# A change to a kernel

A Trainium2 kernel in raw Bass. Each change is traced through the code before it is run; then its result is given, and at the end why.

## The inputs

From the reference program:

~~~python
kernel_name = 'mk_early_fusion_d1_tok_img512_r4_66f2b7'
~~~

The reference program's inputs, by name, type and shape:

~~~text
x: float32 [32, 128, 50, 3]
txt: float32 [32, 128, 128]
L0_tok_W0: float32 [3, 64]
L0_tok_as0: float32 [4, 16]
L0_tok_ad0: float32 [4, 16]
L0_tok_bg0: float32 [64]
L0_tok_R0: float32 [3, 64]
L0_tok_g0: float32 [64]
L0_tok_b0: float32 [64]
L0_tok_W1: float32 [64, 128]
L0_tok_as1: float32 [4, 32]
L0_tok_ad1: float32 [4, 32]
L0_tok_bg1: float32 [128]
L0_tok_R1: float32 [64, 128]
L0_tok_g1: float32 [128]
L0_tok_b1: float32 [128]
L0_tok_W2: float32 [128, 64]
L0_tok_as2: float32 [4, 16]
L0_tok_ad2: float32 [4, 16]
L0_tok_bg2: float32 [64]
L0_tok_R2: float32 [128, 64]
L0_tok_g2: float32 [64]
L0_tok_b2: float32 [64]
L0_tok_fpW: float32 [3200, 128]
L0_tok_fpb: float32 [128]
L0_tok_fng: float32 [128]
L0_tok_fnb: float32 [128]
L0_tok_edge_index: int32 [2, 148]
L0_attn_w_k1: float32 [128, 128]
L0_attn_w_k2: float32 [128, 128]
L0_attn_w_v1: float32 [128, 128]
L0_attn_w_v2: float32 [128, 128]
L0_attn_w_q1: float32 [128, 128]
L0_attn_w_q2: float32 [128, 128]
L0_attn_conv_k_w: float32 [128, 1, 4]
L0_attn_conv_k_b: float32 [128]
L0_attn_conv_v_w: float32 [128, 1, 4]
L0_attn_conv_v_b: float32 [128]
L0_attn_conv_q_w: float32 [128, 1, 4]
L0_attn_conv_q_b: float32 [128]
L0_attn_gate_d_w: float32 [128, 128]
L0_attn_gate_d_b: float32 [128]
L0_attn_gate_lr_w: float32 [128, 128]
L0_attn_gate_lr_b: float32 [128]
L0_attn_gate_m_w: float32 [128, 128]
L0_attn_gate_m_b: float32 [128]
L0_attn_w_out: float32 [128, 128]
L0_attn_mem_w1: float32 [256, 128]
L0_attn_mem_w2: float32 [128, 256]
L0_attn_mom1: float32 [256, 128]
L0_attn_mom2: float32 [128, 256]
L0_ffn_router_w: float32 [8, 128]
L0_ffn_w1: float32 [8, 512, 128]
L0_ffn_b1: float32 [8, 512]
L0_ffn_w2: float32 [8, 128, 512]
L0_ffn_b2: float32 [8, 128]
~~~

## The kernel

This version passes the check below. Parts that the changes do not touch are left out, as marked.

~~~python
import numpy as np
import concourse.bass as bass
from concourse import mybir
from contextlib import ExitStack
G, J, DIN = 4096, 50, 3
HEADS = 4
F0, F1, F2 = 64, 128, 64
P = 128
GH = 2
STEPS = G // (P * GH)
J_EDGES = 2 * (J - 1) + J
CJ = 4
NCH = (J + CJ - 1) // CJ
NCOL = CJ * P
JP = NCH * CJ
# ... lines 16 to 19 left out
NT = [NT0, GH * NCH, NCH]
# ... lines 21 to 23 left out
PAIRS = [(n + 1) // 2 for n in NT]
P0 = [0, PAIRS[0], PAIRS[0] + PAIRS[1]]
NPAIR = sum(PAIRS)
BATCHES = [(n + 3) // 4 for n in NT]
B0 = [0, BATCHES[0], BATCHES[0] + BATCHES[1]]
NBATCH = sum(BATCHES)
SQN = 6
TOK = GH * 2 * P
SQT = TASKS - (NT0 + 1) // 2
SQP = (NT0 + 1) // 2
E, FF = 8, 512
MT = FF // P
# ... lines 36 to 48 left out
def build(nc, A, out):
# ... lines 50 to 52 left out
    with ctx:
# ... lines 54 to 82 left out
        wq1, wq2, mw1, mw2, wout = (const(n) for n in ("wq1", "wq2", "mw1", "mw2", "wout"))
# ... lines 84 to 91 left out
        chain_counts = setup_const("chain")
# ... lines 93 to 112 left out
        S = R[:, 0:NS].rearrange("p (a j r) -> p a j r", a=GH, r=8)
# ... lines 114 to 132 left out
        Xn = x2(y0 + 4096, TOK).rearrange("p (t d) -> p t d", d=P)
        XT, Q1, QD = (x2(y0 + 4096 + k * TOK, TOK) for k in (1, 2, 3))
        RT = XT
# ... lines 136 to 178 left out
        mhalf = sb("mhalf", [P, 1])
        carrier = sb("carrier", [P, 3])
# ... lines 181 to 194 left out
        HD = SQ[:, 0:MT, :]
        banks = ctx.enter_context(nc.psum_tensor("bank", [P, 8, NCOL], fp32))
        bank = [banks[:, i, :] for i in range(8)]
# ... lines 198 to 219 left out
        def pair_out(l, m):
# ... lines 221 to 225 left out
                return X1c[:, CJ * g:CJ * g + CJ, j * P:j * P + 2 * P]
            if l == 1:
                o = m * NCOL
                return X2[:, :, o:o + joints(m) * P]
# ... lines 230 to 236 stand in the diff
            return bank[(1, 2, 6, 7)[k] if l == 1 else (1, 2, 3, 4)[k]]
        c_loaded = sem("c_loaded")
        raw_ok = sem("raw_ok")
        setup_ps = sem("setup_ps")
# ... lines 241 to 277 left out
        h_ok = sem("h_ok")
        xt_ps = sem("xt_ps")
        xt_sb = sem("xt_sb")
        q1_ps = sem("q1_ps")
        q1_sb = sem("q1_sb")
        q2_ps = sem("q2_ps")
# ... lines 284 to 312 left out
        hid_ps = sem("hid_ps")
        hid_sb = sem("hid_sb")
        eo_ps = sem("eo_ps")
        acc_ok = sem("acc_ok")
# ... lines 317 to 333 left out
        def _(sp):
            for primed in (g_use, y_ok, ho_ok, eo_ps, d_ps, acc_ok, hid_sb, t_ok, stored):
# ... lines 336 to 348 left out
            def store(t):
                sp.wait_ge(acc_ok, t * E + E + 1)
# ... lines 351 to 353 left out
            def iteration(s, moe, nxt):
                text(s)
                if nxt:
                    next_pose(s + 1)
                if moe:
                    store(s - 1)
# ... lines 360 to 365 left out
            with sp.If(graph == 0):
                next_pose(0)
                iteration(0, False, True)
                with sp.Fori(1, STEPS - 1) as s:
                    iteration(s, True, True)
                iteration(STEPS - 1, True, False)
                store(STEPS - 1)
            with sp.If(graph != 0):
                with sp.Fori(0, STEPS) as s:
                    step_any(s)
            sp.wait_ge(stored, STEPS * 32 + 1)
        @block.gpsimd
        def _(pool):
            TT = nc.gpsimd.tensor_tensor
            LINKS = 7
            links = [0]
            nc.gpsimd.memset(dX0[:], 0.0)
            nc.gpsimd.memset(mhalf[:], -0.5)
# ... lines 384 to 391 left out
            def link(ins, w):
                links[0] += 1
                ins.then_inc(pool_link, 1)
                pool.wait_ge(pool_link, w * LINKS + links[0])
            def before_memset(k):
                TT(spare[:, k:k + 1], mhalf[:], mhalf[:], ALU.add)
            def scores_0(w):
                links[0] = 0
# ... lines 400 to 435 left out
            def differences_1(s):
                pool.wait_ge(parts_ok, s * 2 + 1)
                pool.wait_ge(x_ok, s * NPAIR + PAIRS[0])
# ... lines 439 to 453 left out
            def iteration(s, nxt):
                differences_1(s)
                if nxt:
                    pool.wait_ge(r_ps, s * NPAIR + P0[1] + 1)
                    scores_0(s + 1)
                    edges_0(s + 1)
                    pool.wait_ge(z_ps, s * TASKS + T0[2] + 9)
                    pose_pads(s + 1)
                query_pads(s)
                if nxt:
                    squares_0(s + 1)
# ... lines 465 to 473 left out
            with pool.If(graph == 0):
# ... lines 475 to 477 left out
                iteration(0, True)
                with pool.Fori(1, STEPS - 1) as s:
                    iteration(s, True)
                iteration(STEPS - 1, False)
            with pool.If(graph != 0):
                scores_0(0)
                edges_0(0)
                with pool.Fori(0, STEPS) as s:
                    step_any(s)
        @block.tensor
        def _(pe):
# ... lines 489 to 512 left out
            def keep_warm(k, b):
                for _ in range(k):
                    mm(b[:], sel1[:, 0, :], sel1[:, 0:4, :].rearrange("p j f -> p (j f)"), start=True, stop=True)
            def neighbours_any(s, l):
# ... lines 517 to 533 left out
                with pe.Fori(0, J) as jp:
# ... lines 535 to 575 left out
            def variance(s, l, i):
                base = T0[l]
                tasks = range(4 * i, min(4 * i + 4, NT[l]))
                if l == 0:
                    pe.wait_ge(sqp_ok, s * SQP + tasks[-1] // 2 + 1)
                    pe.wait_ge(sq_ok, s * SQT + (tasks[-1] + 1) // 2)
                else:
                    pe.wait_ge(sq_ok, s * SQT + NT0 // 2 + base - NT0 + tasks[-1] + 1)
                for n in tasks:
                    q, cols = n % 4, width(l, n)
                    v = V1[:, VR - 1 - i:2 * VR - 1 - i] if l == 1 else V2[:, VR - 2 - 2 * i:2 * VR - 2 - 2 * i]
                    last = mm(bV[32 * q:32 * q + 32, 0:cols], v, SQ[:, n % SQN, 0:cols],
                              start=(i == 0), stop=(n + 4 >= NT[l]), skip_group_check=True)
                last.then_inc(v_ps, 1)
# ... lines 590 to 599 left out
            def variance_rows(s, l):
                pe.wait_ge(vw_sb, s * 3 + l + 1)
                for q in range(CJ):
                    last = nc.tensor.transpose(bank[0][:, q * P:q * P + P], VW[:, q * P:q * P + P], ident)
                last.then_inc(vt_ps, 1)
# ... lines 605 to 625 left out
            def scores(s, l, i):
                pe.wait_ge(x_ok, s * NPAIR + P0[l] + min(2 * i + 2, PAIRS[l]))
# ... lines 628 to 643 left out
            def projection(s, m):
# ... lines 645 to 650 left out
                if m == PAIRS[2] - 1:
# ... lines 652 to 659 left out
            def alpha_parts(s, l, warm):
                pe.wait_ge(exp_ok, s * 3 + l + 1)
                keep_warm(warm, bank[1])
# ... lines 663 to 703 left out
            def own(s, l, n):
                c, gh = task(l, n)
                k, cols = T0[l] + n, joints(c) * P
                o = c * NCOL
                z = bZ[k % 2]
                pe.wait_ge(zs_ok, s * TASKS + k - 1)
                if k - NT0 >= 2:
                    pe.wait_ge(sq_ok, s * SQT + NT0 // 2 + k - NT0 - 1)
                if l == 1:
                    mm(z[:, 0:cols], WR1[64 * gh:64 * gh + 64, :], X1[64 * gh:64 * gh + 64, o:o + cols],
                       start=True, stop=False)
                else:
                    for g in range(GH):
                        mm(z[64 * g:64 * g + 64, 0:cols], WR2[:], X2[:, g, o:o + cols], start=True, stop=False,
                           skip_group_check=True)
            def plus_neighbours(s, l, n, chain):
# ... lines 720 to 722 left out
                ta = TAs[(k - NT0) % (3 if chain else 2)]
                mm(bZ[k % 2][:, 0:cols], (C1 if l == 1 else C2)[:], ta[:, 0:cols],
                   start=False, stop=True, skip_group_check=(l == 2)).then_inc(z_ps, 1)
            def graph_layer(s, l, chain, tail, moe):
                lag = 2 if chain else 1
                for n in range(NT[l] + lag + 1):
                    if n < NT[l] and chain:
                        if l == 2 and n == 1 and tail:
                            added(s - 1, 3)
                        if n == 0:
                            if l == 1:
                                product_d(s, l, 0)
                            alphas_ready(s, l)
# ... lines 736 to 745 stand in the diff
                    if l == 1 and n == 6 and tail:
                        token_logits(s - 1)
                    first = 7 if l == 1 and tail else 4 + lag
                    if n == 7 and l == 1 and tail:
                        pe.wait_ge(lgm_ok, s)
                    done = n - lag - 1
                    if n == first:
                        variance(s, l, 0)
                    elif done > 3 and (done % 4 == 3 or done == NT[l] - 1):
                        variance(s, l, done // 4)
            def token_columns(t, b):
                pe.wait_ge(ho_ok, t + 2)
                columns_of(Xn, b)
            def token_logits(t):
                pe.wait_ge(xt_sb, t * 2 + 2)
# ... lines 761 to 763 left out
            def up(t, e, units=range(MT)):
                for m in units:
                    k = e * MT + m
                    if m >= 2:
                        pe.wait_ge(hid_sb, t * E * MT + k)
                    mm(hidden_bank(e, m), w1[:, k * P:k * P + P], XT2[:], start=True, stop=True).then_inc(hid_ps, 1)
            def down(t, e, units=range(MT)):
                b = bank[expert_bank(e)]
                for m in units:
                    k = e * MT + m
                    pe.wait_ge(hid_sb, t * E * MT + k + 2)
                    for q in range(4):
                        last = mm(b[:, q * P:q * P + P], HD[:, m, q * P:q * P + P], w2[:, k * P:k * P + P],
                                  start=(m == 0 and q == 0), stop=(m == MT - 1), skip_group_check=True)
                if MT - 1 in units:
# ... lines 779 to 784 stand in the diff
                    last = nc.tensor.transpose(bank[5][0:E, q * P:q * P + P], gate[:, q, :], ident)
                last.then_inc(gt_ps, 1)
            def expert_bias(t):
                pe.wait_ge(gt_sb, t + 1)
                for q in range(4):
                    last = mm(bank[5][:, q * P:q * P + P], GT[0:E, q * P:q * P + P], b2, start=True, stop=True)
                last.then_inc(bo_ps, 1)
            def columns_of(xn, b):
                for q in range(4):
                    last = nc.tensor.transpose(b[:, q * P:q * P + P], xn[:, q, :], ident[:])
                last.then_inc(xt_ps, 1)
            def window(w, main, tail, moe):
                t = w - 1
                if main:
                    pe.wait_ge(yt_sb, w * 4 + 4)
                    for n in range(NT0):
                        if n == 2 and tail:
                            pe.wait_ge(hf_ok, t + 1)
                        own_0(w, n)
                        if n % 4 == 1 and n >= 5:
# ... lines 805 to 852 stand in the diff
                        last = mm(bank[0][:, q * P:q * P + P], rs[:, q:q + 1].to_broadcast([P, P]), ident,
                                  start=True, stop=True)
                    last.then_inc(nb_ps, 1)
                if main:
# ... lines 857 to 861 left out
                if moe:
                    up(t - 1, 6)
                    down(t - 1, 6)
# ... lines 865 to 869 left out
                if moe:
                    up(t - 1, 7)
# ... lines 872 to 876 left out
                if moe:
                    down(t - 1, 7, (0, 1))
                if main and tail:
                    if moe:
                        pe.wait_ge(hid_sb, t * E * MT + 1)
                    alpha_parts(w, 1, 0 if moe else 12)
                if moe:
                    down(t - 1, 7, (2, 3))
                if tail and not main:
# ... lines 886 to 890 left out
                    last = mm(bank[5][:, q:q + 1], QS[:, q * P:q * P + P], one[:], start=True, stop=True)
                last.then_inc(ss_ps, 1)
            def experts(t):
                pe.wait_ge(lgm_ok, t + 1)
                for e in range(E):
                    if e == 2:
                        gate_rows(t)
                    up(t, e)
                    if e == 2:
                        expert_bias(t)
# ... lines 901 to 924 stand in the diff
                    if m >= 2 and (m % 2 == 1 or m == PAIRS[1] + 1):
                        scores(s, 1, (m - 2) // 2)
                    if tail and m == 3:
                        up(t, 1, (0, 1))
                    if tail and m == 4:
# ... lines 930 to 935 stand in the diff
                    gate_rows(t)
                    up(t, 2)
                    expert_bias(t)
                    pe.wait_ge(s_sb, s * 2 + 2)
                    down(t, 2)
                    up(t, 3)
# ... lines 942 to 965 stand in the diff
                    if m == 5 and nxt:
                        pe.wait_ge(y_ok, s + 3)
                        pose_rows(s + 1, (0, 1))
                    if m == 7 and nxt:
                        pose_rows(s + 1, (2, 3))
                window(s + 1, nxt, True, tail)
            def step_any(s):
                pe.wait_ge(y_ok, s + 2)
                pose_rows(s, range(4))
                window(s, True, False, False)
                for l in (1, 2):
# ... lines 977 to 979 left out
                    graph_layer(s, l, False, False, False)
                    variance_rows(s, l)
                    rstd_rows(s, l)
                    pe.wait_ge(rp_ok, s * 3 + l + 1)
                    for m in range(PAIRS[l] + 2):
                        if m < PAIRS[l]:
# ... lines 986 to 988 left out
                        if m >= 2 and l == 1 and (m % 2 == 1 or m == PAIRS[l] + 1):
                            scores(s, l, (m - 2) // 2)
                window(s + 1, False, True, False)
                experts(s)
                added(s, 7)
            pe.wait_ge(flag_ok, 1)
            graph = pe.value_load(flag[0:1, 0:1])
            with pe.If(graph == 0):
                pe.wait_ge(y_ok, 2)
# ... lines 998 to 1007 stand in the diff
                with pe.Fori(0, STEPS) as s:
                    step_any(s)
        @block.scalar
        def _(act):
            A_ = nc.scalar.activation
            act.wait_ge(setup_ps, 1)
            A_(W0bd[:], bank[3][:, 0:P], ACT.Copy)
            A_(sel1[:].rearrange("p j f -> p (j f)"), sel1f[:], ACT.Copy)
            A_(sel2[:].rearrange("p j f -> p (j f)"), sel2f[:], ACT.Copy)
            for part in range(3):
                r = slice(VR * part, VR * part + VR)
                A_(oh[r, :], ident[r, r], ACT.Copy)
            A_(one[:], ones[:, 0:1], ACT.Copy)
            A_(identb[:], ident[:], ACT.Copy).then_inc(setup_sb, 1)
            def softmax_any(s, l):
                for again in range(2):
                    with act.Fori(0, J) as jp:
                        if l == 1 and again:
                            A_(XJ[:, 0, :], X1[:, bass.ds(jp * P, P)], ACT.Copy).then_inc(g_xj, 1)
                        if l == 2 and again:
                            A_(XJ, X2[:, :, bass.ds(jp * P, P)], ACT.Copy).then_inc(g_xj, 1)
                        act.wait_ge(ge_in, ((s * 3 + l) * 2 + again) * J + jp + 1)
                        A_(GW, GW, ACT.Exp).then_inc(ge_out, 1)
                        if l and again:
                            act.wait_ge(g_tp, (s * 2 + (l - 1)) * J + jp + 1)
                            for gh in range(GH):
                                A_(AT[:, 0, gh, :], bank[gh][0:AR, :].bitcast(bf16), ACT.Copy)
                            if l == 1:
                                A_(HG[:, 0, :], bank[6][:, 0:P], ACT.Copy)
                                A_(HG[:, 1, :], bank[7][:, 0:P], ACT.Copy).then_inc(g_at, 1)
                            else:
                                A_(HG[:, 0, :], bank[6][:, 0:P], ACT.Copy).then_inc(g_at, 1)
# ... lines 1040 to 1045 left out
            def pose_columns(s, b):
                act.wait_ge(yt_ps, s * 4 + b + 1)
                n = min(4, NCH - 4 * b) * P
                A_(YT[:, 4 * b * P:4 * b * P + n], bank[5 if b % 2 else 0][:, 0:n], ACT.Copy).then_inc(yt_sb, 1)
            def take_0(s, n):
# ... lines 1051 to 1053 left out
                A_(out0(n), z, ACT.Copy).then_inc(zs_ok, 1)
# ... lines 1055 to 1058 left out
            def variance_out(s, l):
                act.wait_ge(v_ps, s * NBATCH + B0[l] + BATCHES[l])
                A_(VW, bV[:], ACT.Copy).then_inc(vw_sb, 1)
            def rstd_out(s, l):
                act.wait_ge(rg_ps, s * 3 + l + 1)
                A_(RP[:], bank[0][0:RR, 0:NCOL // 2].bitcast(bf16), ACT.Copy).then_inc(rp_ok, 1)
            def gelu(s, l, m):
                act.wait_ge(u_ok, s * NPAIR + P0[l] + m + 1)
                dst = pair_out(l, m)
                A_(dst, dst, ACT.Gelu, bias=v(f"b{l}"), scale=v(f"g{l}")).then_inc(x_ok, 1)
            def scores_out(s, l):
                act.wait_ge(sr_ps, s * 2 + l)
                SC = score_rows(l)
                A_(SC[:, 0, :], bank[3][:], ACT.Copy)
                A_(SC[:, 1, :], bank[4][:], ACT.Copy).then_inc(sr_sb, 1)
                act.wait_ge(s_ps, s * 2 + l)
                for gh in range(GH):
                    for h in range(2):
                        last = A_(joint_view(l, 0, gh, h), score_view(l, 0, gh, h), ACT.Copy)
                last.then_inc(s_sb, 1)
            def alphas_out(s, l):
                for k in range(2):
                    act.wait_ge(at_ps, s * 8 + 4 * (l - 1) + k + 1)
                    A_(AT[:, 0, k, :], alpha_bank(l, k)[0:AR, :].bitcast(bf16), ACT.Copy).then_inc(at_act, 1)
            def take_d(s, l, n):
# ... lines 1084 to 1086 left out
                if l == 1:
                    if n >= 2:
                        act.wait_ge(t_ok, s * AGG + k)
                    A_(DR[:, gh, c % 2, 0:cols], bD[:, 0:cols], ACT.Copy).then_inc(d_sb, 1)
                else:
                    if n >= 3:
                        act.wait_ge(t_ok, s * AGG + k - 1)
                    A_(HS[c % 3][:, 0:cols], bD[:, 0:cols], ACT.Copy).then_inc(d_sb, 1)
# ... lines 1095 to 1105 left out
            def graph_layer(s, l, chain, tail):
                lag = 2 if chain else 1
                if chain:
                    take_d(s, l, 0)
                for n in range(NT[l] + lag):
                    if n + 1 < NT[l] and chain:
                        take_d(s, l, n + 1)
                    if n >= lag:
                        square(s, l, n - lag)
                    if l == 1 and n == 5 and tail:
                        token_columns(s - 1)
                    if l == 1 and n == 9 and tail:
                        token_weights(s - 1)
            def token_columns(t):
                act.wait_ge(xt_ps, t * 2 + 2)
                A_(XT2[:], bank[5][:], ACT.Copy).then_inc(xt_sb, 1)
# ... lines 1122 to 1125 left out
            def hidden(t, e, units=range(MT)):
                if 0 in units:
                    act.wait_ge(eo_ps, t * E + e + 1)
                for m in units:
                    k = e * MT + m
                    act.wait_ge(hid_ps, t * E * MT + k + 1)
                    A_(HD[:, m, :], hidden_bank(e, m), ACT.Gelu, bias=vec[:, FB1 + k:FB1 + k + 1]).then_inc(hid_sb, 1)
            def gate_out(t):
                act.wait_ge(gt_ps, t + 1)
                A_(GT[0:E, :], bank[5][0:E, :], ACT.Copy).then_inc(gt_sb, 1)
            def key_squares(t):
                act.wait_ge(qd_ok, t + 1)
                A_(QS, QD, ACT.Square).then_inc(cs_ok, 1)
            def window(w, main, tail, moe):
# ... lines 1140 to 1172 stand in the diff
                if main:
                    scores_out(w, 1)
                if tail:
                    for m in range(2):
                        act.wait_ge(mh_ps, t * 2 + m + 1)
                        A_(MH[:, m, :], bank[5 * m][:], ACT.Tanh, scale=0.5).then_inc(mh_th, 1)
                if moe:
                    hidden(t - 1, 6)
                if main and tail:
                    numerators(w, 1, Fb)
                if tail:
                    act.wait_ge(rt_ps, t + 1)
                    A_(RT, bank[0][:], ACT.Copy, scale=0.5).then_inc(rt_sb, 1)
                if moe:
                    hidden(t - 1, 7)
                if main and tail:
                    alphas_out(w, 1)
                if tail and not main:
                    token_columns(t)
                    token_weights(t)
            def experts(t):
                for e in range(E):
                    if e == 2:
                        gate_out(t)
                    hidden(t, e)
            def iteration(s, moe, nxt):
                t = s - 1
                if moe:
                    act.wait_ge(eo_ps, t * E + 1)
                graph_layer(s, 1, True, moe)
                variance_out(s, 1)
                A_(carrier[:, 2:3], mhalf[:], ACT.Gelu)
                if moe:
                    hidden(t, 0)
                rstd_out(s, 1)
                for m in range(PAIRS[1]):
                    gelu(s, 1, m)
                    if moe and m == 3:
                        hidden(t, 1, (0, 1))
                    if moe and m == 4:
                        hidden(t, 1, (2, 3))
                scores_out(s, 2)
                if moe:
                    gate_out(t)
                    hidden(t, 2)
                numerators(s, 2, Fb)
                if nxt:
                    numerators(s + 1, 0, F0b)
                if moe:
                    hidden(t, 3)
                alphas_out(s, 2)
                if moe:
                    act.wait_ge(eo_ps, t * E + 5)
                graph_layer(s, 2, True, False)
                variance_out(s, 2)
                A_(carrier[:, 2:3], mhalf[:], ACT.Gelu)
                if moe:
                    hidden(t, 4)
                rstd_out(s, 2)
                for m in range(PAIRS[2]):
# ... lines 1233 to 1244 stand in the diff
                window(s, True, False, False)
                for l in (1, 2):
                    if l == 2:
                        scores_out(s, 2)
                    softmax_any(s, l)
                    graph_layer(s, l, False, False)
                    variance_out(s, l)
                    A_(carrier[:, 2:3], mhalf[:], ACT.Gelu)
                    rstd_out(s, l)
                    for m in range(PAIRS[l]):
                        gelu(s, l, m)
                window(s + 1, False, True, False)
# ... lines 1257 to 1260 left out
            with act.If(graph == 0):
                numerators(0, 0, F0b)
                for b in range(4):
                    pose_columns(0, b)
                window(0, True, False, False)
# ... lines 1266 to 1274 stand in the diff
                with act.Fori(0, STEPS) as s:
                    step_any(s)
        @block.vector
        def _(dve):
            TT, TS, STT = nc.vector.tensor_tensor, nc.vector.tensor_scalar, nc.vector.scalar_tensor_tensor
            LINKS, LINKS_ANY = 213, 123
            links, start = [0], [0]
# ... lines 1282 to 1318 left out
            def link(ins):
                links[0] += 1
                ins.then_inc(dve_link, 1)
                dve.wait_ge(dve_link, start[0] + links[0])
# ... lines 1323 to 1412 left out
            def attend_any(s, l):
# ... lines 1414 to 1449 left out
                with dve.Fori(0, J) as jp:
# ... lines 1451 to 1453 left out
                with dve.Fori(0, J) as jp:
# ... lines 1455 to 1461 left out
                if l == 0:
                    nc.vector.memset(GY.rearrange("p g j r -> p (g j r)"), 0.0)
                    dve.drain()
                    with dve.Fori(0, J) as jp:
# ... lines 1466 to 1500 left out
                with dve.Fori(0, J) as jp:
# ... lines 1502 to 1527 left out
            def neighbours(s, l, n, chain):
# ... lines 1529 to 1532 left out
                if not chain:
# ... lines 1534 to 1574 left out
            def normalise(s, l, m):
# ... lines 1576 to 1580 left out
                elif l == 0:
                    dst, b = dst.rearrange("p (j t) -> p j t", t=P), b[:, :, 0:P]
                elif l == 1:
                    b = b[:, :, 0:joints(m) * P]
                elif 2 * m + 1 < NCH:
# ... lines 1586 to 1592 left out
            def moments(srcs):
# ... lines 1594 to 1597 left out
                nc.vector.memset(carrier[:, 1:2], 0.0)
# ... lines 1599 to 1604 left out
            def pose_token(t):
# ... lines 1606 to 1621 left out
                for k in range(4):
                    last = TS(Xn[:, k, :], Hf[:, k, :], mv[:, k, 0:1], rs[:, k:k + 1], ALU.subtract, ALU.mult)
                last.then_inc(h_ok, 1)
            def query_silu(t):
                dve.wait_ge(q1_th, t + 1)
                STT(Q1, QD, 1.0, bank[2][:], ALU.add, ALU.mult).then_inc(q1_sb, 1)
# ... lines 1628 to 1656 left out
            def attention_norm(t):
                for k in range(4):
                    last = TS(Xn[:, k, :], HN[:, k, :], mv[:, k, 0:1], rs[:, k:k + 1], ALU.subtract, ALU.mult)
# ... lines 1660 to 1665 left out
            def top_two(t, part):
                if part == 0:
                    dve.wait_ge(rexp_ok, t + 1)
                    link(nc.vector.tensor_reduce(den4[:], LG[:], mybir.AxisListType.X, ALU.add))
                    link(nc.vector.reciprocal(den4[:], den4[:]))
                    link(TT(PB[:], LG[:], den4[:].unsqueeze(2).to_broadcast([P, 4, 8]), ALU.mult))
                elif part == 1:
                    nc.vector.memset(carrier[:, 1:2], 0.0)
                    for k in range(4):
                        last = nc.vector.max(top[:, k, :], PB[:, k, :])
                    link(last)
                elif part == 2:
                    nc.vector.memset(carrier[:, 1:2], 0.0)
                    for k in range(4):
                        last = nc.vector.max_index(tix[:, k, :], top[:, k, :], PB[:, k, :])
                    link(last)
                elif part == 3:
                    link(nc.vector.tensor_copy(tif[:], tix[:]))
                    link(TT(mx4[:], top[:, :, 0], top[:, :, 1], ALU.add))
                    link(TS(mx4[:], mx4[:], 1e-9, None, ALU.add))
                elif part == 4:
                    link(nc.vector.reciprocal(mx4[:], mx4[:]))
                    link(TT(gw[:], top[:, :, 0:2], mx4[:].unsqueeze(2).to_broadcast([P, 4, 2]), ALU.mult))
                else:
                    i3 = iota8[:].rearrange("p (t e) -> p t e", t=4)
                    for k in range(2):
                        g = gate if k == 0 else gtmp
                        link(TT(g[:], i3, tif[:, :, k:k + 1].to_broadcast([P, 4, 8]), ALU.is_equal))
                        link(TT(g[:], g[:], gw[:, :, k:k + 1].to_broadcast([P, 4, 8]), ALU.mult))
                    TT(gate[:], gate[:], gtmp[:], ALU.add).then_inc(gate_ok, 1)
            def add_expert(t, e):
                if e == 0:
                    dve.wait_ge(gate_ok, t + 1)
                    dve.wait_ge(stored, t * 32 + 1)
                dve.wait_ge(eo_ps, t * E + e + 2)
                dve.wait_ge(acc_ok, t * E + e + 1)
                b = bank[expert_bank(e)]
                for k in range(4):
                    last = STT(Ho[:, k, :], b[:, k * P:k * P + P], gate[:, k, e:e + 1], (Ho if e else HN)[:, k, :],
                               ALU.mult, ALU.add)
                last.then_inc(acc_ok, 1)
            def add_bias(t):
                dve.wait_ge(acc_ok, t * E + 3)
                dve.wait_ge(bo_ps, t + 1)
                hof = Ho[:].rearrange("p t d -> p (t d)")
                link(TT(hof, bank[5][:], hof, ALU.add))
            def window(w, main, tail, moe):
# ... lines 1713 to 1730 stand in the diff
                    key_norms(t)
                if tail:
                    keys(t)
                if main:
                    scores_out(w, 1)
                    if chain[0]:
# ... lines 1737 to 1739 left out
                if main and chain[0]:
# ... lines 1741 to 1743 left out
                if moe:
                    add_expert(t - 1, 6)
                if tail:
                    attention_out(t)
                if main and tail:
                    attention_moments(t)
                if main and chain[0]:
                    alphas_out(w, 1)
                if moe:
                    add_expert(t - 1, 7)
                if tail and not main:
                    attention_moments(t)
                if tail:
                    inverse_std(4)
                if tail and not main:
                    attention_norm(t)
# ... lines 1760 to 1779 stand in the diff
                    exponents_0(s + 1)
                scores_out(s, 2)
                edge_sums(2, S)
                exponents(2, Fb, Mx)
                if moe:
                    add_bias(t)
                alphas(s, 2, Fb, Mx, Al)
# ... lines 1787 to 1795 stand in the diff
                        alphas(s + 1, 0, F0b, M0, Al0, (n // 3,))
# ... lines 1797 to 1809 stand in the diff
                for e in range(E):
                    if e == 2:
                        add_bias(t)
                    add_expert(t, e)
            def step_any(s):
                links[0] = 0
                start[0] = s * LINKS_ANY + FIRST_ANY
                window(s, True, False, False)
                for l in (1, 2):
# ... lines 1819 to 1824 left out
                    for m in range(PAIRS[l]):
                        normalise(s, l, m)
                window(s + 1, False, True, False)
# ... lines 1828 to 1830 left out
            chain = [True]
            dve.wait_ge(flag_ok, 1)
            graph = dve.value_load(flag[0:1, 0:1])
            with dve.If(graph == 0):
                exponents_0(0)
                alphas(0, 0, F0b, M0, Al0)
# ... lines 1837 to 1851 stand in the diff
            with dve.If(graph != 0):
                dve.wait_ge(e0_ok, 1)
                attend_any(0, 0)
                FIRST_ANY = links[0]
                with dve.Fori(0, STEPS) as s:
                    step_any(s)
                    assert links[0] == LINKS_ANY, links[0]
def _layout(i):
# ... lines 1860 to 1865 left out
    x = a["x"].reshape(STEPS, GH, P, J, DIN)
    o["x"] = np.concatenate([x, x[0:1]])
    o["txt"] = a["txt"].reshape(STEPS, GH, P, P)
# ... lines 1869 to 1893 left out
    chain = ((abs(apart) <= 1) & (np.arange(JP) < J)[None]).astype(f)
    o["chain"] = np.broadcast_to(chain.reshape(1, J * JP), (P, J * JP))
# ... lines 1896 to 1924 left out
    o["vec"] = np.concatenate([np.stack(cols, 1), n["b1"].reshape(E * MT, P).T], 1)
    o["rows"] = np.broadcast_to(np.concatenate([t["fpb"], t["fng"], t["fnb"]])[None], (P, 3 * P))
    o["fpW"] = twice(t["fpW"].reshape(J, F2, P).transpose(1, 0, 2).reshape(F2, J * P))
    o["wq1"], o["wq2"], o["wout"] = m["w_q1"].T, m["w_q2"].T, m["w_out"].T
# ... lines 1929 to 1931 left out
    o["w1"] = n["w1"].transpose(2, 0, 1).reshape(P, E * FF)
    o["w2"] = n["w2"].transpose(2, 0, 1).reshape(MT, P, E, P).transpose(1, 2, 0, 3).reshape(P, E * FF)
# ... lines 1934 to 1936 left out
def kernel(**inputs):
# ... lines 1938 to 1945 left out
    out = nc.dram_tensor("out_0", (STEPS, GH, 2, P, P), mybir.dt.float32, kind="ExternalOutput").ap()
    build(nc, aps, out)
    r = _run(nc, [arrays], core_ids=[0])
    return r.results[0]["out_0"].reshape(STEPS * GH, 2 * P, P)
~~~

## The check

Each version is built for the chip and then run in the instruction-level simulator with its race detector on. The run must end, and the outputs must be finite and agree with the reference within bounds. A version can fail by a data race, a semaphore race, a deadlock, NaN or inf, wrong values, a read of memory that it has not written, or a refusal by the build. The simulator fills memory that was never written with NaN and refuses most reads of bytes that still belong to an earlier tile. The race detector takes semaphore waits and drains, with what follows from them, as order. Queue order serves between TensorE's matmuls and transposes, except in the row-tile case below; on another engine it does not order a compute instruction's write after an earlier compute instruction's read, whatever the distance. It also counts as data races, when nothing orders them, two engines on one PSUM bank and 32-partition quadrant, reads included; two matmuls from different row tiles of one tiling mode into one bank and quadrant; and two Pool instructions in which different Q7 cores both read or both write the same 16 partitions, the cores being counted from each operand's start partition. A wait on an engine's compute instruction covers its earlier compute instructions. Most reads of SBUF or PSUM bytes last written under another tensor's name are refused, padding included.

## Change 1, to the kernel above

~~~diff
--- before.py
+++ after.py
@@ -230,7 +230,7 @@
             o, e = 2 * m * NCOL, min(2 * (m + 1) * NCOL, J * P)
             return X1[:, o:e]
         def expert_bank(e):
-            return (3, 4, 6, 7, 3, 3, 4, 3)[e]
+            return (5, 4, 6, 7, 5, 5, 4, 3)[e]
         def hidden_bank(e, m):
             return bank[{1: (0, 5), 5: (6, 7)}.get(e, (1, 2))[m % 2]]
         def alpha_bank(l, k):
@@ -736,10 +736,14 @@
                         spread_alpha(s, l, n)
                         if n + 1 < NT[l]:
                             product_d(s, l, n + 1)
-                    if n == lag and l == 1 and moe:
-                        added(s - 2, 7)
+                        if n == 1:
+                            if l == 1 and moe:
+                                added(s - 2, 7)
+                            own(s, l, 0)
+                            own(s, l, 1)
                     if lag <= n < NT[l] + lag:
-                        own(s, l, n - lag)
+                        if n >= 4 or not chain:
+                            own(s, l, n - lag)
                         plus_neighbours(s, l, n - lag, chain)
                     if l == 1 and n == 4 and tail:
                         token_columns(s - 1, bank[5])
@@ -779,6 +783,8 @@
                     last.then_inc(eo_ps, 1)
             def added(t, e):
                 pe.wait_ge(acc_ok, t * E + e + 2)
+            def hidden_done(t, e):
+                pe.wait_ge(hid_sb, t * E * MT + e * MT + MT + 1)
             def gate_rows(t):
                 pe.wait_ge(gate_ok, t + 1)
                 for q in range(4):
@@ -805,48 +811,50 @@
                             if moe:
                                 keep_warm(2, bank[0])
                             variance(w, 0, n // 4 - 1)
-                        if n == 11 and tail:
-                            pe.wait_ge(h_ok, t + 1)
-                            columns_of(Xn, bank[1])
-                elif tail:
+                    variance(w, 0, BATCHES[0] - 1)
+                    variance_rows(w, 0)
+                if tail:
                     pe.wait_ge(h_ok, t + 1)
                     columns_of(Xn, bank[1])
-                if tail:
                     pe.wait_ge(xt_sb, t * 2 + 1)
                     mm(bank[2][:], wq1[:], XT[:], start=True, stop=True).then_inc(q1_ps, 1)
-                if main:
-                    variance(w, 0, BATCHES[0] - 1)
-                    variance_rows(w, 0)
-                if tail:
-                    pe.wait_ge(q1_sb, t + 1)
-                    mm(bank[1][:], wq2[:], Q1, start=True, stop=True).then_inc(q2_ps, 1)
-                if moe:
-                    up(t - 1, 5)
-                    down(t - 1, 5)
+                if moe:
+                    up(t - 1, 5, (0, 1))
                 if main:
                     if not moe:
                         keep_warm(8, bank[3])
                     rstd_rows(w, 0)
-                    if moe:
-                        keep_warm(3, bank[4])
+                if tail:
+                    pe.wait_ge(q1_sb, t + 1)
+                    mm(bank[1][:], wq2[:], Q1, start=True, stop=True).then_inc(q2_ps, 1)
+                if moe:
+                    up(t - 1, 5, (2, 3))
+                    if not main:
+                        down(t - 1, 5)
+                if main:
                     pe.wait_ge(rp_ok, w * 3 + 1)
                 if tail:
                     pe.wait_ge(q2_sb, t + 1)
                 for m in range(PAIRS[0] + 2) if main else ():
-                    if moe and m in (2, 3):
-                        keep_warm(5 - m, bank[4])
+                    if moe and m == 1:
+                        down(t - 1, 5, (0, 1))
+                        hidden_done(t - 1, 5)
+                    if moe and m == 2:
+                        down(t - 1, 5, (2, 3))
                     if moe and m == PAIRS[0] + 1:
                         keep_warm(4, bank[0])
                     if m < PAIRS[0]:
                         spread_rstd(w, 0, m)
                     if m >= 2 and (m % 2 == 1 or m == PAIRS[0] + 1):
-                        if m == 3 and moe:
-                            added(t - 1, 5)
                         scores(w, 0, (m - 2) // 2)
                     if m == 5 and tail:
+                        if moe:
+                            added(t - 1, 5)
                         key_norms(t)
                 if tail:
                     if not main:
+                        if moe:
+                            added(t - 1, 5)
                         key_norms(t)
                     pe.wait_ge(nr_ok, t + 1)
                     for q in range(4):
@@ -901,24 +909,28 @@
                     if e:
                         added(t, e - 1)
                     down(t, e)
-            def iteration(s, tail, moe, nxt):
+            def layer_1(s, tail, moe):
                 t = s - 1
                 graph_layer(s, 1, True, tail, moe)
                 variance_rows(s, 1)
                 if tail:
                     up(t, 0)
-                    down(t, 0)
+                    down(t, 0, (0, 1))
                 else:
                     keep_warm(18, bank[3])
                 rstd_rows(s, 1)
-                keep_warm(3, bank[4])
+                if tail:
+                    down(t, 0, (2,))
+                    hidden_done(t, 0)
                 pe.wait_ge(rp_ok, s * 3 + 2)
                 for m in range(PAIRS[1] + 2):
+                    if m == 2 and tail:
+                        down(t, 0, (3,))
                     if m in (2, 3):
-                        keep_warm(5 - m, bank[4])
+                        keep_warm(2, bank[4])
                     if m < PAIRS[1]:
                         spread_rstd(s, 1, m)
-                    if tail and m == 2:
+                    if tail and m == 3:
                         added(t, 0)
                     if tail and m == 11:
                         added(t, 1)
@@ -930,6 +942,8 @@
                         up(t, 1, (2, 3))
                     if tail and m == 6:
                         down(t, 1)
+            def layer_2(s, tail, nxt):
+                t = s - 1
                 score_columns(s, 2)
                 product_d(s, 2, 0)
                 if tail:
@@ -942,24 +956,28 @@
                     pe.wait_ge(f_ok, s * 2 + 2)
                     down(t, 3)
                 alpha_parts(s, 2, 2 if tail else 30)
-                graph_layer(s, 2, True, tail, moe)
+                graph_layer(s, 2, True, tail, False)
                 variance_rows(s, 2)
                 if tail:
                     up(t, 4)
-                    down(t, 4)
+                    down(t, 4, (0, 1))
                 else:
                     keep_warm(18, bank[3])
                 rstd_rows(s, 2)
-                keep_warm(3, bank[4])
+                if tail:
+                    down(t, 4, (2,))
+                    hidden_done(t, 4)
                 pe.wait_ge(rp_ok, s * 3 + 3)
                 for m in range(PAIRS[2] + 2):
                     if m == 2:
-                        keep_warm(3, bank[4])
+                        if tail:
+                            down(t, 4, (3,))
+                        keep_warm(2, bank[4])
                     if m == 3:
                         keep_warm(1, bank[0])
                     if m < PAIRS[2]:
                         spread_rstd(s, 2, m)
-                    if tail and m == 2:
+                    if tail and m == 5:
                         added(t, 4)
                     if m >= 2:
                         projection(s, m - 2)
@@ -998,10 +1016,13 @@
                 pose_rows(0, range(4))
                 window(0, True, False, False)
                 alpha_parts(0, 1, 12)
-                iteration(0, False, False, True)
+                layer_1(0, False, False)
+                layer_2(0, False, True)
+                layer_1(1, True, False)
                 with pe.Fori(1, STEPS - 1) as s:
-                    iteration(s, True, True, True)
-                iteration(STEPS - 1, True, True, False)
+                    layer_2(s, True, True)
+                    layer_1(s + 1, True, True)
+                layer_2(STEPS - 1, True, False)
                 added(STEPS - 2, 7)
                 experts(STEPS - 1)
             with pe.If(graph != 0):
@@ -1140,33 +1161,31 @@
                 t = w - 1
                 for n in range(NT0) if main else ():
                     take_0(w, n)
-                    if n == 11 and tail:
-                        act.wait_ge(xt_ps, t * 2 + 1)
-                        A_(XT, bank[1][:], ACT.Copy).then_inc(xt_sb, 1)
-                if tail:
-                    if not main:
-                        act.wait_ge(xt_ps, t * 2 + 1)
-                        A_(XT, bank[1][:], ACT.Copy).then_inc(xt_sb, 1)
+                if main:
+                    variance_out(w, 0)
+                    if not tail:
+                        A_(carrier[:, 2:3], mhalf[:], ACT.Gelu)
+                if tail:
+                    act.wait_ge(xt_ps, t * 2 + 1)
+                    A_(XT, bank[1][:], ACT.Copy).then_inc(xt_sb, 1)
                     act.wait_ge(q1_ps, t + 1)
                     A_(QD, bank[2][:], ACT.Tanh, scale=0.5).then_inc(q1_th, 1)
+                if moe:
+                    hidden(t - 1, 5, (0, 1))
                 if main:
-                    variance_out(w, 0)
+                    rstd_out(w, 0)
                 if tail:
                     act.wait_ge(q2_ps, t + 1)
                     A_(QC[:, :, 3:], bank[1][:].rearrange("p (b t) -> p b t", b=GH), ACT.Copy, scale=0.5)\
                         .then_inc(q2_sb, 1)
-                if main:
-                    A_(carrier[:, 2:3], mhalf[:], ACT.Gelu)
-                if moe:
-                    hidden(t - 1, 5)
-                if main:
-                    rstd_out(w, 0)
+                if moe:
+                    hidden(t - 1, 5, (2, 3))
                 if tail:
                     act.wait_ge(cv_ok, t + 1)
                     A_(QS, QD, ACT.Tanh, scale=0.5).then_inc(qd_th, 1)
                 for m in range(PAIRS[0]) if main else ():
                     gelu(w, 0, m)
-                    if m == 1 and tail:
+                    if m == 2 and tail:
                         key_squares(t)
                 if tail and not main:
                     key_squares(t)
@@ -1233,12 +1252,13 @@
                     gelu(s, 2, m)
                     if m >= 5 and nxt:
                         pose_columns(s + 1, m - 5)
-                if nxt:
-                    pose_columns(s + 1, 2)
-                    pose_columns(s + 1, 3)
-                    if moe:
-                        act.wait_ge(eo_ps, t * E + 6)
-                window(s + 1, nxt, True, moe)
+            def between(w, moe):
+                A_(carrier[:, 2:3], mhalf[:], ACT.Gelu)
+                pose_columns(w, 2)
+                pose_columns(w, 3)
+                if moe:
+                    act.wait_ge(eo_ps, (w - 2) * E + 6)
+                window(w, True, True, moe)
             def step_any(s):
                 for b in range(4):
                     pose_columns(s, b)
@@ -1266,9 +1286,14 @@
                 numerators(0, 1, Fb)
                 alphas_out(0, 1)
                 iteration(0, False, True)
-                with act.Fori(1, STEPS - 1) as s:
+                between(1, False)
+                iteration(1, True, True)
+                with act.Fori(2, STEPS - 1) as s:
+                    between(s, True)
                     iteration(s, True, True)
+                between(STEPS - 1, True)
                 iteration(STEPS - 1, True, False)
+                window(STEPS, False, True, True)
                 experts(STEPS - 1)
             with act.If(graph != 0):
                 softmax_any(0, 0)
@@ -1713,18 +1738,20 @@
                 t = w - 1
                 if tail:
                     pose_token(t)
-                    query_silu(t)
                 if main:
                     rstd(w, 0)
                 if tail:
+                    query_silu(t)
                     convolve(t)
-                if moe:
+                if moe and not main:
                     add_expert(t - 1, 5)
                 for m in range(PAIRS[0]) if main else ():
                     normalise(w, 0, m)
+                    if m == 1 and moe:
+                        add_expert(t - 1, 5)
                     if m == 2 and tail:
                         conv_silu(t)
-                    if m == 5 and tail:
+                    if m == PAIRS[0] - 1 and tail:
                         key_norms(t)
                 if tail and not main:
                     conv_silu(t)
@@ -1760,20 +1787,19 @@
                     logits(t)
             def iteration(s, moe, nxt):
                 t = s - 1
-                links[0] = 0
                 for n in range(NT[1]):
                     neighbours(s, 1, n, True)
                     if moe and n == 1:
                         attention_norm(t)
                     if moe and n == 6:
                         logits(t)
-                    if moe and 10 <= n < 16:
-                        top_two(t, n - 10)
+                    if moe and 10 <= n <= 20 and n % 2 == 0:
+                        top_two(t, (n - 10) // 2)
                 rstd(s, 1)
-                if moe:
-                    add_expert(t, 0)
                 for m in range(PAIRS[1]):
                     normalise(s, 1, m)
+                    if moe and m == 1:
+                        add_expert(t, 0)
                     if moe and m == 8:
                         add_expert(t, 1)
                 if nxt:
@@ -1787,9 +1813,8 @@
                 split_alphas(s, 2)
                 if moe:
                     add_expert(t, 2)
+                    add_expert(t, 3)
                 alphas_out(s, 2)
-                if moe:
-                    add_expert(t, 3)
                 for n in range(NT[2]):
                     neighbours(s, 2, n, True)
                     if nxt and n in (1, 3, 6):
@@ -1797,13 +1822,12 @@
                 if nxt:
                     coordinates(s + 1, 0)
                 rstd(s, 2)
-                if moe:
-                    add_expert(t, 4)
                 for m in range(PAIRS[2]):
                     normalise(s, 2, m)
+                    if moe and m == 1:
+                        add_expert(t, 4)
                     if nxt and m < 4:
                         coordinates_by_parts(m)
-                window(s + 1, nxt, True, moe)
             def experts(t):
                 for part in range(6):
                     top_two(t, part)
@@ -1837,15 +1861,19 @@
                 coordinates(0, 0)
                 coordinates(0, 1)
                 window(0, True, False, False)
-                start[0] += links[0]
                 iteration(0, False, True)
-                first = start[0] + links[0]
-                with dve.Fori(1, STEPS - 1) as s:
-                    start[0] = s * LINKS + (first - LINKS)
+                window(1, True, True, False)
+                iteration(1, True, True)
+                first = links[0]
+                with dve.Fori(2, STEPS - 1) as s:
+                    links[0], start[0] = 0, s * LINKS + (first - 2 * LINKS)
+                    window(s, True, True, True)
                     iteration(s, True, True)
                     assert links[0] == LINKS, links[0]
-                start[0] = first + (STEPS - 2) * LINKS
+                links[0], start[0] = 0, first + (STEPS - 3) * LINKS
+                window(STEPS - 1, True, True, True)
                 iteration(STEPS - 1, True, False)
+                window(STEPS, False, True, True)
                 experts(STEPS - 1)
             chain[0] = False
             links[0], start[0] = 0, 0
~~~

### Trace

1. Hunks in order.
- `expert_bank`: experts 0, 4 and 5 move from bank 3 to bank 5.
- PE `graph_layer`: in chained layers `own(.,0)` and `own(.,1)` are issued at n=1, and `added(s-2,7)` moves there.
- New `hidden_done`, on `hid_sb`.
- PE `window`: token columns come after `variance_rows`; `up`/`down` of expert 5 are split; `added(t-1,5)` goes before `key_norms`.
- PE `iteration` becomes `layer_1` and `layer_2`; `down` of experts 0 and 4 is split; `added(t,0)` moves to m=3 and `added(t,4)` to m=5.
- PE main loop is rotated.
- ACT `window` is reordered; `between` is new; the ACT loop starts at 2.
- DVE `window` and `iteration` are reordered; link counting is rebased; the loop starts at 2.

2. `own` at n=1. Chained lag is 2. At n=1 `own` 0 and 1 go to `bZ[k % 2]`, two different banks. At n=2 and 3 only `plus_neighbours` 0 and 1 run; from n=4 `own(n-2)` runs, so each task gets one `own`. For l=1, n=1, k=NT0+1: `pe.wait_ge(zs_ok, s * TASKS + k - 1)` asks for NT0 takes, all of layer 0. No wait needs a later `plus_neighbours`. For l=2, `added(s - 1, 3)` at n=1 stands before the `own` calls. For l=1, `added(s - 2, 7)` does too. The banks of `bZ` are in lines left out; no cycle appears.

3. `hidden_done`: `hid_sb >= t*32 + e*4 + 5`. With one priming increment that means units 0..3 of e are done. In `layer_1`, ACT's `hidden(t, 0)` precedes `rstd_out`, and PE's `up(t, 0)` precedes the wait. It can be met.

4. Window at a middle trip, w=5, t=4, moe. PE: `variance_rows`, `h_ok`, columns into bank 1, `xt_sb`, q1 into bank 2, `up(3,5,(0,1))`, `rstd_rows`, `q1_sb`, q2 into bank 1, `up(3,5,(2,3))`. ACT: `variance_out`, XT, Tanh of bank 2, `hidden(3,5,(0,1))`, `rstd_out`, q2 copy, `hidden(3,5,(2,3))`, `cv_ok`. DVE: `pose_token`, `rstd`, `query_silu`, `convolve`. Each wait meets an increment issued earlier in this joint order. ACT's `key_squares` after gelu 2 needs `conv_silu`, which DVE runs after normalise 2. No deadlock is seen.

5. Does expert 5 in bank 5 meet `key_norms`, which writes `bank[5][:, q:q + 1]`? With main, `added(t - 1, 5)` stands just before it at m=5; without main likewise. DVE adds expert 5 after normalise 1, which needs only spread 1. Ordered by that `added`.

6. Does expert 4 in bank 5 meet `pose_rows(s + 1, (0, 1))`? ACT reads pose column 1 from bank 5. `added(t, 4)` at m=5 precedes the pose rows at m=5. DVE adds expert 4 after normalise 1, and PE's `down(t, 4, (3,))` at m=2 completes it. Closed.

7. Does expert 0 in bank 5 meet expert 1's hidden? `hidden_bank(1, m)` is bank 0 or bank 5. In `layer_1`, `added(t, 0)` at m=3 comes before `up(t, 1, (0, 1))` in the same trip. Its wait is `acc_ok >= t*8 + 2`, which is primed 1 plus the add of expert 0. The loop path is safe there.

8. DVE links. `start` stays 0 through `iteration(1, True, True)`, so `first = links[0]`. At s=2 `start = 2*213 + first - 426 = first`. STEPS is 16; trips 2..14 are 13, and the tail start is `first + 13*213`. The body is one window plus one iteration, the same two calls as before, so 213 stands. PE: `layer_1(1)`, loop s=1..14 ending with `layer_1(15)`, then `layer_2(15)`. ACT and DVE issue the same windows 1..16. Counts agree.

9. The other caller of `up` and `down` is PE's `experts(t)`, which the diff leaves as it was, while the banks under it changed. Its body: `pe.wait_ge(lgm_ok, t + 1)`; then per e, `up(t, e)`, `if e: added(t, e - 1)`, `down(t, e)`.
- e=0: `up(t,0)` into banks 1, 2; `down(t,0)` writes bank 5 in all 128 partitions and increments `eo_ps`.
- e=1: `up(t,1)` runs before `added(t,0)`. Unit m=0 writes bank 0. Unit m=1 writes bank 5 with `start=True`; `up` waits only `if m >= 2`, and then on `hid_sb`.

10. Who reads bank 5 at that time? DVE `experts` runs six `top_two` parts, then `add_expert(t, 0)`: `dve.wait_ge(eo_ps, t * E + e + 2)`, then `STT(Ho..., b[:, k * P:k * P + P], gate..., HN..., ALU.mult, ALU.add)` with b = bank 5. The only signal of that read is `acc_ok`, and PE waits for it in `added(t,0)`, after `up(t,1)`. Could another wait order it? The last waits before unit 1 are `down(t,0)`'s `hid_sb` waits, raised by ACT's `hidden(t,0)`, which waits on `eo_ps` and `hid_ps`, neither raised by DVE's add. `gate_rows` waits `gate_ok` only at e=2. Nothing orders the write after the read.

11. The write is a TensorE matmul over all of bank 5 and the read is VectorE on the same bank and quadrants. The PSUM page of the Trainium skill says the hardware does not arbitrate two engines on one bank and quadrant, and a guard by semaphore is required. Before the change b was bank 3, which `hidden_bank(1)` does not touch, so the missing wait did no harm. PE may also overwrite the sum before DVE reads it, so values would be wrong as well; unit m=3 writes bank 5 again, also before `added(t,0)`.

12. Is the path reached? In the chained branch `experts(STEPS - 1)` closes the program; in the other branch `step_any` calls `experts(s)` at each step. Both branches run it.

13. The remaining expert pairs in `experts`. At e=2 `gate_rows` and `expert_bias` use bank 5 after the add of expert 0, by `added(t,0)` at e=1. At e=4 and e=5 `down` into bank 5 follows `added(t,3)` and `added(t,4)`; `up(t,5)` into banks 6 and 7 follows `added(t,3)`. Only expert 1's unit 1 (and 3) is exposed.

14. Weighing: the unordered write of bank 5 by `up(t,1)` against the read by `add_expert(t,0)` exists on every schedule, since no wait chain joins them. Wrong values follow from the same fault, but the race detector reports the pair. No build refusal or deadlock was found ahead of it. The forecast is a data race on PSUM bank 5.

Verdict before the run: it fails with a data race (chance of passing: 4 in 100).

### Result

The version failed with a data race.

~~~text
PsumBankConflict: PSUM bank conflict (core 0): DVE READ(bank) and the earlier PE WRITE(bank) both use PSUM bank 5, partitions 0-31, and nothing orders them: the earlier instruction is PE instruction #13939 and engine DVE is only synchronized with PE instructions through #13937.
Prior Instruction I-4991 :  PE Matmult out=[dt.float32@bank_set+2560:[[4096, 128], [1, 512]]] in=[dt.float32@XT2_set:[[512, 128], [1, 512]], dt.float32@c_w1_set+640:[[4096, 128], [1, 128]]] start_tensor_calc=True stop_tensor_calc=True tile_size=(128, 128) tile_position=(0, 0)  update:S[hid_ps]++1
Current Instruction I-14610 : DVE TensorScalarPtr wait:S[acc_ok]>=121 out=[dt.float32@Ho_set:[[512, 128], [1, 128]]] in=[dt.float32@bank_set+2560:[[4096, 128], [1, 128]], dt.float32@router_set:[[128, 128], [1, 1]], dt.float32@HN_set:[[512, 128], [1, 128]]] op0=AluOpType.mult reverse0=False op1=AluOpType.add reverse1=False apply_transpose=False is_tensor_scalar_addr=False is_scalar_tensor_tensor=True is_tensor_tensor_scan=False negate_second_output=False 
~~~

## Trying a fix

Steps 9 and 10 found it: `c_w1_set+640` is k = 5, expert 1's unit 1, offset 2560 is bank 5, and `acc_ok>=121` is 15 * 8 + 1, the add of expert 0. PE #13939 precedes `added(t, 0)`; the change to `expert_bank` exposed this.

~~~diff
--- before.py
+++ after.py
@@ -904,4 +904,6 @@
                     if e == 2:
                         gate_rows(t)
+                    if e == 1:
+                        added(t, 0)
                     up(t, e)
                     if e == 2:
~~~

The earlier wait, `acc_ok >= t * E + 2`, puts both bank 5 writes of `up(t, 1)` after the add of expert 0. That add needs only `down(t, 0)` and the gates, so no cycle arises, and no count changes. The failing pair lies at t = 15, so the chained loop had mostly run; later expert pairs keep their waits. A fault in the remaining tail or in left-out bank uses is the remaining risk. Chance of passing: 88 in 100.

The patched version passed the check.

The pass confirms that the missing wait in `experts` was the fault that stopped the run, and no second one showed; the patched version was not run on a chip. The patch cures it. The add of expert 0 needs more than `down(t, 0)` and the gates: it also waits for `stored` and for the `acc_ok` count of the adds before it. Those adds are complete once PE has passed the `added` call that precedes `experts(t)` or closes the previous step, so the earlier wait still closes no cycle. The wait also holds back unit 0 of expert 1, which writes bank 0, so that unit's overlap with the add of expert 0 is given up, as in `layer_1`. The kept `added(t, e - 1)` is redundant at e=1. The bank map stays whole.

## Why change 1 failed

The deciding rule is the check's, and the Trainium skill's PSUM page agrees: two engines on one bank and quadrant must be ordered. Before the change expert 0 used bank 3, which expert 1's hidden units never touch, so the late `added(t, 0)` was enough. A chip could be harmed, by a collision or by DVE reading a hidden unit in place of the expert's sum; not run.

The trace in hindsight. Steps 9 to 11 decided it, and they hold. Recounted, these numbers hold too: `hid_sb` at 4e+5 within a token, 13 loop trips from 2 to 14, `start` equal to `first` at s=2, `acc_ok` at t*8+2.

The message shows the write as the earlier of the two in the simulator, the overwrite that step 11 also named. Steps 2 and 5 rest partly on left-out lines, the banks of `bZ` and the waits in `normalise`. The pass of the patched version, which differs only in `experts`, settles those doubts for the path that the simulator ran.

To carry over. When a buffer table such as `expert_bank` is remapped, check every caller that uses the banks, unchanged ones too. For each new sharing, find what orders the last reader before the next writer; between two engines that is a wait or a chain of waits.
